# A change to a kernel

A Trainium2 kernel in raw Bass. Each change is traced through the code before it is run; then its result is given, and at the end why.

## The inputs

The reference program's inputs, by name, type and shape:

~~~text
L0_attn_x: float32 [2, 1024, 128]
L0_attn_Wqkv: float32 [128, 384]
L0_attn_Wo: float32 [128, 128]
L0_ffn_sg: float32 [352, 128]
L0_ffn_su: float32 [352, 128]
L0_ffn_sd: float32 [128, 352]
L0_ffn_rg: float32 [7, 352, 128]
L0_ffn_ru: float32 [7, 352, 128]
L0_ffn_rd: float32 [7, 128, 352]
L0_ffn_wr: float32 [7, 128]
L0_ffn_rb: float32 [7]
L1_attn_ln_gamma: float32 [128]
L1_attn_ln_beta: float32 [128]
L1_attn_W_qkv: float32 [384, 128]
L1_attn_b_qkv: float32 [384]
L1_attn_W_out: float32 [128, 128]
L1_attn_b_out: float32 [128]
L1_ffn_wq: float32 [128, 128]
L1_ffn_wk: float32 [128, 128]
L1_ffn_wv: float32 [128, 128]
L1_ffn_wp: float32 [128, 128]
L1_ffn_wo: float32 [128, 128]
L1_ffn_ln1_g: float32 [128]
L1_ffn_ln1_b: float32 [128]
L1_ffn_ln2_g: float32 [128]
L1_ffn_ln2_b: float32 [128]
L1_ffn_sel_w: float32 [128, 32]
L1_ffn_keys: float32 [32, 128, 128]
L1_ffn_values: float32 [32, 128, 128]
~~~

## The kernel

This version passes the check below. Parts that the changes do not touch are left out, as marked.

~~~python
from contextlib import ExitStack, contextmanager
import numpy as np
import concourse.bass as bass
from concourse import mybir
from concourse.alu_op_type import AluOpType as ALU
F32 = mybir.dt.float32
F32R = mybir.dt.float32r
BF16 = mybir.dt.bfloat16
ACT = mybir.ActivationFunctionType
AX = mybir.AxisListType
P = 128
NB, L = 2, 1024
# ... lines 13 to 16 left out
NG = TT // GT
# ... lines 18 to 25 left out
NE0, FI = 8, 352
FCH = [(0, 128), (128, 128), (256, 96)]
NE1 = 32
SLOTS = 4
# ... lines 30 to 41 left out
class Steps:
    def __init__(self, eng, sem):
        self.eng, self.sem, self.base, self.k, self.i, self.per = eng, sem, 0, 0, None, 0
    def now(self):
        return self.base + self.k if self.i is None else self.base + self.i * self.per + self.k
    def __call__(self, ins):
        ins.then_inc(self.sem, 1)
        self.k += 1
    def settle(self):
        self.eng.wait_ge(self.sem, self.now())
    @contextmanager
    def loop(self, trips, per):
        self.base, self.k, self.per = self.base + self.k, 0, per
        with self.eng.Fori(0, trips) as i:
            self.i = i
            yield i
        assert self.k == per, (self.k, per)
        self.base, self.k, self.i = self.base + trips * per, 0, None
def two_layers(nc, A, out):
    with ExitStack() as ctx:
# ... lines 62 to 67 left out
        def sem(name):
            return ctx.enter_context(nc.semaphore(name))
# ... lines 70 to 76 left out
        g_dram = nc.dram_tensor("g_dram", [NE1, TT * P], F32)
# ... lines 78 to 89 left out
        w_rt1 = sb("w_rt1", [P, NE1])
# ... lines 91 to 120 left out
        lg, lg2 = (BIG[:, k * 1024:k * 1024 + TT * (NE1 + 8)].rearrange("p (t x) -> p t x", t=TT) for k in range(2))
        gate = BIG[:, 2048:2048 + TT * NE1].rearrange("p (t x) -> p t x", t=TT)
        GTs = BIG[0:NE1, 4096:4096 + TT * P]
        m8 = sb("m8", [P, TT, 8])
        rp = sb("rp", [P, TT, 8])
        sm = sb("sm", [P, 2, TT])
        nil = sb("nil", [P, 1])
        gb = [Qs[:].rearrange("p s t -> p (s t)")[:, k * TT * P:(k + 1) * TT * P] for k in range(2)] + \
            [Ks[:].rearrange("p s t -> p (s t)")[:, TT * P:2 * TT * P]]
        wg = Ks[:].rearrange("p s t -> p (s t)")[:, 0:4 * FI].rearrange("p (s a f) -> p s a f", s=2, a=2)
        wd = Ks[:].rearrange("p s t -> p (s t)")[:, 4 * FI:4 * FI + 6 * P].rearrange("p (s c f) -> p s c f", s=2, c=3)
        h0 = BIG[:, 0:3 * GW].rearrange("p (c t) -> p c t", c=3)
        h0p = BIG_r[:, 3 * GW:15 * GW].rearrange("p (r a c t) -> p r a c t", r=2, a=2, c=3)
        sg = SRC[:].rearrange("p t d -> p (t d)")[:, 0:3 * GW].rearrange("p (c t) -> p c t", c=3)
        xw = rt
        xwp = [t[:].rearrange("p (a t) -> p a t", a=2) for t in (Eh, El)]
        wgp = [t.rearrange("p (r k f) -> p r k f", r=2, k=2) for t in (
            PR_r[:, 2:4, :].rearrange("p a t -> p (a t)")[:, 0:4 * FI],
            Vt_r[:].rearrange("p n k d -> p (n k d)")[:, 0:4 * FI])]
        wdp = rope_r[:].rearrange("p a t -> p (a t)")[:, 0:12 * P]\
            .rearrange("p (a r c f) -> p a r c f", a=2, r=2, c=3)
        we = Ks[:].rearrange("p s t -> p (s t)")[:, 0:4 * P].rearrange("p (s a f) -> p s a f", s=2, a=2)
        XTh, XTl = (t[:].rearrange("p a t -> p (a t)") for t in (Ah, Al))
        wsp = PR_r[:, 2:4, :].rearrange("p a (s k r f) -> p (a s) k r f", s=2, k=2, r=2)
        hf, hhi, hlo = (t[:, 4 * k * GW:4 * (k + 1) * GW].rearrange("p (a t) -> p a t", a=4)
                        for k, t in enumerate((BIG, BIG_r, BIG_r)))
        acc = PR[:].rearrange("p a (b t) -> p (a b) t", b=2)[:, 0:NG, :]
        x_in = [sem(f"x_in{g}") for g in range(NG)]
        w_in, rope_in, c_in = map(sem, "w_in rope_in c_in".split())
        stage = {e: sem(f"stage_{e}") for e in ("sp", "act", "pool", "pe", "dve")}
        own_dve, own_pool, own_act = sem("own_dve"), sem("own_pool"), sem("own_act")
        rs_in, rs_ok, rs_out, src_ok, xadd_ok = map(sem, "rs_in rs_ok rs_out src_ok xadd_ok".split())
        at_in = [sem(f"at_in{s}") for s in range(2)]
        atn_ok, wo_ok, var_ok, sd_ok, xn_ok, xT_ok, xs_ok, xs_used = map(
            sem, "atn_ok wo_ok var_ok sd_ok xn_ok xT_ok xs_ok xs_used".split())
        proj_ok, split_k, stq_out, stk_out, v_ok, xres = map(
            sem, "proj_ok split_k stq_out stk_out v_ok xres".split())
        qin_ok = sem("qin_ok")
        kin_ok, split_q, lgt_ok, ex_in, ex_ok, gate_ok, gtp_ok, gt_ok = map(
            sem, "kin_ok split_q lgt_ok ex_in ex_ok gate_ok gtp_ok gt_ok".split())
        w_out_ok = sem("w_out_ok")
        wp_in, table_in, table_split, wsplit = map(sem, "wp_in table_in table_split wsplit".split())
        qk_in = [sem(f"qk_in{s}") for s in range(SLOTS)]
        m_in = [sem(f"m_in{s}") for s in range(SLOTS)]
        o_out = [sem(f"o_out{s}") for s in range(2)]
        v_ready, s_done, max_done, mt_done, mt_copied = map(
            sem, "v_ready s_done max_done mt_done mt_copied".split())
        st_done, exp_done, pv_done, o_copied = map(
            sem, "st_done exp_done pv_done o_copied".split())
        pad_in, khi_ok, qhi_ok = map(sem, "pad_in khi_ok qhi_ok".split())
        ws_in = [sem(f"ws_in{s}") for s in range(2)]
        prep_ps, prep_mul, prep_add, prep_split = map(sem, "prep_ps prep_mul prep_add prep_split".split())
        rs_done, rmax, rexp, rt_done, rev_a, rev_d, rpv = map(
            sem, "rs_done rmax rexp rt_done rev_a rev_d rpv".split())
        ro_copied = sem("ro_copied")
        rv_ready = sem("rv_ready")
        ew_in = [sem(f"ew_in{s}") for s in range(2)]
        gb_in = [sem(f"gb_in{s}") for s in range(3)]
        gt_ok_a, gt_out, hlo_ok_d = map(sem, "gt_ok_a gt_out hlo_ok_d".split())
# ... lines 180 to 185 stand in the diff
        y_out = sem("y_out")
        block = ctx.enter_context(nc.Block())
        N_CONST = 7
        def meet(eng, me, k):
            if k not in MEETINGS:
                return
            k = MEETINGS.index(k) + 1
            eng.sem_inc(stage[me], 1)
            for other in stage:
                if other != me:
                    eng.wait_ge(stage[other], k)
        BACK = [2, 4, 6, 7]
        RING = [0, 1, 7]
        MEETINGS = [3, 4, 9, 10]
        STARTS = {"sp": o_out, "pe": [st_done, rt_done, rpv], "act": [rev_a, ro_copied], "dve": [rev_d]}
        def start(eng, me):
            for signal in STARTS[me]:
                eng.sem_inc(signal, 1)
        def count(n):
            return max(n, 0) if isinstance(n, int) else n
        @block.sync
        def _(e):
            start(e, "sp")
            x_t = A["x"].rearrange("(t p) d -> p t d", p=P)
            for g in range(NG):
                e.dma_start(X[:, GT * g:GT * g + GT, :], x_t[:, GT * g:GT * g + GT, :]).then_inc(x_in[g], 16)
                if g == 0:
                    e.dma_start(ident[:], A["ident"]).then_inc(w_in, 16)
                    e.dma_start(w_qkv[:, 0, :], A["w_qkv"][:, 0, :]).then_inc(w_in, 16)
            e.dma_start(rope[:], A["rope"]).then_inc(rope_in, 16)
            for d, src, w in ((q_stack, 0, L), (k_stack, 1, L), (w_stack, 0, 2 * P)):
                e.dma_start(d[:, MROW:KR, :], A["pad"][src:src + 1, :, 0:w].broadcast_to([NH, KR - MROW, w]))\
                    .then_inc(pad_in, 16)
            loads = [(w_qkv[:, 1:3, :], A["w_qkv"][:, 1:3, :]), (w_out[:], A["w_out"]), (cols[:], A["cols"]),
                     (rows[:], A["rows"]), (rel[:], A["rel"][:, 1:3, :]), (w_rt0[:], A["w_rt0"]), (w_rt1[:], A["w_rt1"])]
            for dst, src in loads:
                e.dma_start(dst, src).then_inc(c_in, 16)
            assert len(loads) == N_CONST
            def q_out(a, g):
                b, half = g // 2, g % 2
                if a == 0:
                    e.wait_ge(split_q, g + 1)
                else:
                    e.wait_ge(qin_ok, 4 * a + g + 1)
                d = q_stack[b * H:(b + 1) * H, :, half * GW:(half + 1) * GW]
                for c in range(TERMS):
                    e.dma_start(d[:, c * DH:(c + 1) * DH, :], hl[:, 0, Q_PARTS[c], :].bitcast(F32)).then_inc(stq_out, 16)
            def k_out(a, g):
                b, half = g // 2, g % 2
                if a == 0:
                    e.wait_ge(split_k, g + 1)
                else:
                    e.wait_ge(kin_ok, 4 * a + g + 1)
                d = k_stack[b * H:(b + 1) * H, :, half * GW:(half + 1) * GW]
                for c in range(TERMS):
# ... lines 241 to 265 left out
            def attention(a):
# ... lines 267 to 285 left out
                with e.Fori(0, NH // SLOTS - 1) as i:
# ... lines 287 to 300 left out
            def relative_attention():
                def position(i, s, last):
# ... lines 303 to 306 left out
                    if not last:
                        load_rel(n + 2, s)
                with e.Fori(0, NH // 2 - 1) as i:
# ... lines 310 to 321 left out
            def load_expert(k, x, s):
                if k == 0:
                    e.dma_start(wg[:, s, :, :], A["gu"][bass.ds(x, 1)].rearrange("x p a f -> (x p) a f"))\
                        .then_inc(ew_in[s], 16)
                    e.dma_start(wd[:, s, :, :], A["dn"][bass.ds(x, 1)].rearrange("x p c f -> (x p) c f"))\
                        .then_inc(ew_in[s], 16)
                else:
                    e.dma_start(we[:, s, :, :], A["kv"][bass.ds(x, 1)].rearrange("x p a f -> (x p) a f"))\
                        .then_inc(ew_in[s], 16)
# ... lines 331 to 340 left out
            def experts(k):
# ... lines 342 to 345 left out
                for x in range([NE0, NE1][k] - 2):
# ... lines 347 to 349 left out
                    if slots <= y < [NE0, NE1][k]:
                        e.wait_ge([xw_ok, hf_ok][k], NG * (y - slots) + NG)
                        load_gate(y, y % slots)
                if k == 1:
                    e.wait_ge(hf_ok, NG * (NE1 - 1 - slots) + NG)
                    load_gate(NE1 - 1, (NE1 - 1) % slots)
# ... lines 356 to 411 left out
        def _(e):
# ... lines 413 to 420 left out
            def front(f):
                a = {1: 0, 3: 1, 4: 2}.get(f)
                a2 = {0: 0, 2: 1, 3: 2}.get(f)
                def gates(g):
                    for t in range(GT):
                        m = transpose(PS[0:NE1, g, t * P:(t + 1) * P], gate[:, GT * g + t, :])
# ... lines 427 to 439 left out
                for g in range(NG):
# ... lines 441 to 458 left out
                    else:
                        w, ne = (w_rt0[:, 0:NE0 - 1], NE0 - 1) if f == 1 else (w_rt1[:], NE1)
                        for t in range(GT):
                            c = (GT * g + t) * NE1
# ... lines 463 to 468 left out
            def attention(a):
# ... lines 470 to 481 left out
                def turned(n, s, x):
                    if x < 3:
                        e.wait_ge(exp_done, 16 * (HB + n) + (1, 2, 2)[x])
                    elif x == 6:
                        e.wait_ge(mt_copied, HB + n + (1 if isinstance(n, int) and n == NH - 1 else 2))
# ... lines 487 to 492 left out
                def values(n, s, kt):
                    e.wait_ge(exp_done, 2 + 16 * (HB + n) + 2 * kt + 2)
                    if kt == 0:
                        e.wait_ge(v_ready, HB + n + 1)
                        if not (isinstance(n, int) and HB + n == 0):
# ... lines 498 to 502 left out
                def position(n, block, s, first=False, ahead=True, rows_next=True):
                    s2 = (s + 2) % SLOTS
                    e.wait_ge(m_in[s], 32 * (NH // SLOTS * a + block + 1))
                    for kt in range(QT):
# ... lines 507 to 512 left out
                        if kt < 2 and not first:
# ... lines 514 to 535 left out
                position(0, 0, 0, first=True)
                with e.Fori(0, NH // SLOTS - 1) as i:
# ... lines 538 to 543 left out
            def relative_attention():
                def prep(n, s, p):
                    if p == 0:
                        e.wait_ge(ws_in[s], 16 * (n // 2 + 1) if isinstance(n, int) else 16 * (n[0] + 1))
                        e.wait_ge(qk_in[s], 64 * (16 + 1 + (n // 2 if isinstance(n, int) else n[0])))
                    num = n if isinstance(n, int) else n[1]
# ... lines 550 to 567 left out
                def position(i, s, last):
                    n = 2 * i + s
                    end = last and s == 1
# ... lines 571 to 601 left out
                with e.Fori(0, NH // 2 - 1) as i:
# ... lines 603 to 615 left out
            def experts0():
                zero_acc(0)
                x_parts = (XTh, XTl)
                def down(v, par, tg, c):
                    lo, w = FCH[c]
                    e.wait_ge(lo_ok, 3 * v + c + 1)
                    m = three(bank(4 + tg), [wdp[0:w, par, r, c, :] for r in range(2)],
                              [h0p[0:w, r, tg % 2, c, :] for r in range(2)], False)
                    if c == 2:
                        m.then_inc(dn_ok, 1)
                def up(place, par, tg, c, k):
# ... lines 627 to 629 left out
                    three(PS[0:w, (6 * tg + place) % 4, :], [wgp[par][:, r, k, lo:lo + w] for r in range(2)], h, True)\
                        .then_inc([g_ps, u_ps][k], 1)
                def unit(x, par, tg, first, last):
                    v = NG * x + tg
                    if tg == 0:
                        e.wait_ge(w0_ok, x + 1)
                    e.wait_ge(h_ok, count(3 * v - 2))
                    up(0, par, tg, 0, 0)
                    e.wait_ge(h_ok, count(3 * v - 1))
                    up(1, par, tg, 1, 0)
                    par2, tg2 = (par, tg - 1) if tg else (1 - par, NG - 1)
                    before = not (first and tg == 0)
                    if before:
                        down(v - 1, par2, tg2, 0)
                    e.wait_ge(sg_ok, count(3 * v))
                    e.wait_ge(xlo_ok, v + 1)
                    up(2, par, tg, 0, 1)
                    if before:
                        down(v - 1, par2, tg2, 1)
                    e.wait_ge(h_ok, count(3 * v))
                    up(3, par, tg, 1, 1)
                    e.wait_ge(sg_ok, 3 * v + 1)
                    up(4, par, tg, 2, 0)
                    if before:
                        down(v - 1, par2, tg2, 2)
                    e.wait_ge(sg_ok, 3 * v + 2)
                    up(5, par, tg, 2, 1)
                for tg in range(NG):
                    unit(0, 0, tg, True, False)
                with e.Fori(0, NE0 // 2 - 1) as i:
                    for s in range(2):
                        for tg in range(NG):
                            unit(2 * i + 1 + s, 1 - s, tg, False, False)
                for tg in range(NG):
                    unit(NE0 - 1, 1, tg, False, True)
                for c in range(3):
                    down(NG * NE0 - 1, 1, NG - 1, c)
            def experts1():
                zero_acc(1)
                def values(s, tg):
                    three(bank(4 + tg), [wsp[:, s, 1, r, :] for r in range(2)], (hhi[:, tg, :], hlo[:, tg, :]), False)\
                        .then_inc(val_ok, 1)
# ... lines 672 to 676 left out
                def unit(i, s, tg):
                    x = SLOTS * i + s
                    v = NG * x + tg
                    early = isinstance(v, int) and v < 3
                    if tg == 0:
                        e.wait_ge(wsp_ok, x + 1)
                    if not (isinstance(v, int) and v < NG):
                        e.wait_ge(hf_ok, v - 3)
                    cols_ = slice(tg * GW, (tg + 1) * GW)
                    three(bank(tg), [wsp[:, s, 0, r, :] for r in range(2)],
                          (XTh[:, cols_], XTl[:, cols_]), True).then_inc(key_ps, 1)
                    if not early:
                        low_ready(x if tg == 3 else x - 1, (tg + 1) % NG)
                        values(s if tg == 3 else (s - 1) % SLOTS, (tg + 1) % NG)
                for s in range(SLOTS):
                    for tg in range(NG):
                        unit(0, s, tg)
                with e.Fori(0, NE1 // SLOTS - 1) as i:
                    for s in range(SLOTS):
                        for tg in range(NG):
                            unit(i + 1, s, tg)
                for tg in range(1, NG):
                    low_ready(NE1 - 1, tg)
# ... lines 700 to 716 left out
        def _(e):
# ... lines 718 to 723 left out
            def layernorm(src, dst, before, done):
                for t in range(GT):
                    own(e.bn_stats(st[:, t, :], src[:, t, :]))
                own.settle()
                for t in range(GT):
                    own(e.bn_aggr(mv[:, t, :], st[:, t, :]))
                own.settle()
# ... lines 731 to 735 left out
                own.settle()
# ... lines 737 to 743 left out
            def front(f):
# ... lines 745 to 753 left out
                def rows_in(g):
# ... lines 755 to 761 left out
                    if a is not None:
# ... lines 763 to 769 left out
                        own.settle()
                    if f in (2, 3):
                        layernorm(xg, sg_, u, src_ok)
                        own.settle()
# ... lines 774 to 788 left out
            def project(f, a2, g):
# ... lines 790 to 793 left out
                if f == 0:
# ... lines 795 to 799 left out
                    own.settle()
# ... lines 801 to 806 left out
                    own.settle()
# ... lines 808 to 830 left out
                own.settle()
                if g + 1 == NG:
                    e.wait_ge(v_ok, 4 * (a2 + 1))
            def route(f):
                m = f == 4
                ne, top = (NE1, 4) if m else (NE0 - 1, 2)
# ... lines 837 to 839 left out
                own.settle()
                own(e.memset(gate[:, :, 0:1], 1.0))
                own.settle()
# ... lines 843 to 847 left out
                if not m:
                    own(e.tensor_tensor(lg2[:, :, 0:ne], ps, rows[:, 2, 0:ne].unsqueeze(1).broadcast_to([P, TT, ne]),
                                        ALU.add))
                    own.settle()
                    own(e.tensor_reduce(sm[:, 0, :], lg2[:, :, 0:ne], AX.X, ALU.max))
                    own.settle()
# ... lines 854 to 856 left out
                    own.settle()
                    own(e.reciprocal(sm[:, 1, :], sm[:, 0, :]))
                    own.settle()
                    own(e.tensor_tensor(val, val, each(sm[:, 1, :]), ALU.mult))
                    own.settle()
                else:
# ... lines 863 to 865 left out
                    own.settle()
                    own(e.reciprocal(val, val))
                    own.settle()
                own.settle()
                for t in range(TT):
                    own(e.max(m8[:, t, :], lg[:, t, 0:ne + 8]))
                own.settle()
                own(e.tensor_copy(rp[:, :, 0:top], m8[:, :, 0:top]))
                own.settle()
                for t in range(TT):
                    own(e.match_replace(lg2[:, t, 0:ne + 8], rp[:, t, :], lg[:, t, 0:ne + 8], 0.0))
                own.settle()
                g0 = gate[:, :, 0:ne] if m else gate[:, :, 1:ne + 1]
                own(e.tensor_tensor(g0, val, lg2[:, :, 0:ne], ALU.subtract))
                own.settle()
                if not m:
                    own(e.tensor_reduce(sm[:, 0, :], g0, AX.X, ALU.add))
                    own.settle()
                    own(e.reciprocal(sm[:, 1, :], sm[:, 0, :]))
                    own.settle()
                    own(e.tensor_tensor(g0, g0, each(sm[:, 1, :]), ALU.mult))
                    own.settle()
                e.sem_inc(gate_ok, 1)
                for g in range(0, NG, 2):
                    e.wait_ge(gtp_ok, NG * m + g + 1)
                    e.tensor_copy(GTs[:, g * GW:(g + 1) * GW], PS[0:NE1, g, :]).then_inc(gt_ok, 1)
                e.wait_ge(gt_ok, 2 * (1 + m))
            def attention(a):
                HB = NH * a
                if a == 0:
                    e.wait_ge(c_in, 16 * N_CONST)
                    e.sem_inc(max_done, 2)
                def row_max(n, s, qt):
                    e.wait_ge(s_done, 8 * (HB + n) + qt + 1)
                    e.tensor_reduce(M[:, s, qt:qt + 1], PS[:, 2 + 2 * (qt % 2):4 + 2 * (qt % 2), :]
                                    .rearrange("p a b -> p (a b)"), AX.X, ALU.max, negate=True).then_inc(max_done, 1)
                with e.Fori(0, NH // SLOTS) as i:
                    for s in range(SLOTS):
                        for qt in range(QT):
                            row_max(SLOTS * i + s, s, qt)
                row_sums(a, 0)
            def relative_attention():
                def prep(n, s, p):
                    e.wait_ge(prep_ps, 4 * n + p + 1)
                    e.wait_ge(prep_add, 2 * n + p // 2)
                    e.tensor_tensor(tA[:, p % 2, :], bank(6), rel[:, p % 2, (p // 2) * GW:(p // 2 + 1) * GW],
                                    ALU.mult).then_inc(prep_mul, 1)
                def row_max(n, s, qt):
                    e.wait_ge(rs_done, 8 * n + qt + 1)
                    e.tensor_reduce(M[:, s, qt:qt + 1], PS[:, 2 * (qt % 2):2 * (qt % 2) + 2, :]
                                    .rearrange("p a b -> p (a b)"), AX.X, ALU.max, negate=True).then_inc(rmax, 1)
                def position(i, s, last):
                    n = 2 * i + s
                    end = last and s == 1
                    for qt in range(QT):
                        u = 8 * n + qt
                        if qt < 7:
                            row_max(n, s, qt + 1)
                        elif not end:
                            row_max(n + 1, 1 - s, 0)
                        e.wait_ge(rt_done, 1 + u + 1)
                        if qt == 0:
                            e.wait_ge(rpv, 1 + n)
                        e.tensor_copy(PQ[:, 4:8, qt * P:(qt + 1) * P], PS[:, 5, :].rearrange("p (k q) -> p k q", k=4))\
                            .then_inc(rev_d, 1)
                        if 2 <= qt < 6 and not end:
                            prep(n + 1, 1 - s, qt - 2)
                for p in range(4):
                    prep(0, 0, p)
                row_max(0, 0, 0)
                with e.Fori(0, NH // 2 - 1) as i:
                    for s in range(2):
                        position(i, s, False)
                position(NH // 2 - 1, 0, True)
                row_sums(2, 0)
                position(NH // 2 - 1, 1, True)
            def zero_acc():
# ... lines 943 to 954 stand in the diff
                def gated(v, x, par, tg, k):
                    if tg == 0:
                        e.wait_ge(gb_in[par], 16 * (k + 1))
                    e.wait_ge(xlo_ok, count(v - 1))
                    e.tensor_tensor(xw[:, tg % 2, :], XT[:, tg * GW:(tg + 1) * GW], gb[par][:, tg * GW:(tg + 1) * GW],
                                    ALU.mult).then_inc(xw_ok, 1)
                def unit(x, par, tg, k, last):
                    v = NG * x + tg
                    if not (last and tg == NG - 1):
                        if tg < NG - 1:
                            gated(v + 1, x, par, tg + 1, k)
                        else:
                            gated(v + 1, x + 1, 1 - par, 0, k)
                    for c, (lo, w) in enumerate(FCH):
                        e.wait_ge(u_ps, 3 * v + c + 1)
                        e.wait_ge(sg_ok, 3 * v + c + 1)
                        e.wait_ge(lo_ok, count(3 * v - 2 + c))
# ... lines 972 to 983 stand in the diff
                for tg in range(NG):
# ... lines 985 to 1006 stand in the diff
                    if not (isinstance(v, int) and v < NG):
                        if tg == NG - 1:
                            e.wait_ge(hlo_ok_d, x)
                        else:
                            e.wait_ge(hlo_ok, (NG - 1) * (x - 1) + tg + 1)
                    e.scalar_tensor_tensor(hf[:, tg, :], bank(tg), 0.0, gb[third[0]][:, tg * GW:(tg + 1) * GW],
# ... lines 1013 to 1025 stand in the diff
                for g in range(NG):
                    e.tensor_copy(acc[:, g, :], bank(4 + g)).then_inc(acc_ok, 1)
            def back_in(k, g):
                e.wait_ge(wo_ok, [4, 16][k] + g + 1)
                xg = X[:, GT * g:GT * g + GT, :].rearrange("p t d -> p (t d)")
                e.tensor_tensor(xg, xg, bank(BACK[g]), ALU.add).then_inc(xres, 1)
                e.wait_ge(xres, 4 * k + g + 1)
            def front2():
                back(0)
                front(2)
            def front3():
                e.wait_ge(wp_in, 16)
                own(e.tensor_copy(wpp[:, 0, :], wp32))
                own.settle()
                e.tensor_tensor(wpp[:, 1, :], wp32, wpp[:, 0, :].bitcast(F32), ALU.subtract).then_inc(wsplit, 1)
                front(3)
            plan = [lambda: front(0), lambda: attention(0), lambda: front(1), experts0, front2,
                    lambda: attention(1), front3, relative_attention, lambda: front(4), experts1]
            for k, run in enumerate(plan):
                run()
                meet(e, "dve", k + 1)
            back(1)
            for g in range(NG):
                back_in(1, g)
        @block.scalar
        def _(e):
            start(e, "act")
            norms = [0]
            def front(f):
                a2 = {0: 0, 2: 1, 3: 2}.get(f)
                def projected(g):
                    if a2 is None or g < 0:
                        return
                    b, half = g // 2, g % 2
                    pr = 5 * g if f == 0 else 20 + 12 * (a2 - 1) + 3 * g
                    if f == 0:
                        e.wait_ge(kin_ok, g + 1)
                        e.wait_ge(stk_out, 16 * TERMS * g)
                        e.activation(hl[:, 1, 0, :], kin[half], ACT.Copy).then_inc(khi_ok, 1)
                        e.wait_ge(qin_ok, g + 1)
                        e.wait_ge(stq_out, 16 * TERMS * g)
                        e.activation(hl[:, 0, 0, :], qk[:, 0, :], ACT.Copy).then_inc(qhi_ok, 1)
                    else:
                        e.wait_ge(proj_ok, pr + 1)
                        e.wait_ge(stk_out, 16 * TERMS * (4 * a2 + g))
                        if f == 2:
                            e.activation(hl[:, 1, 0, :], bank(3), ACT.Identity, bias=cols[:, 3:4]).then_inc(khi_ok, 1)
                        else:
                            e.activation(hl[:, 1, 0, :], bank(3), ACT.Copy).then_inc(khi_ok, 1)
                        e.wait_ge(proj_ok, pr + 2)
                        e.wait_ge(stq_out, 16 * TERMS * (4 * a2 + g))
                        if f == 2:
                            e.activation(hl[:, 0, 0, :], bank(1), ACT.Identity, bias=cols[:, 2:3]).then_inc(qhi_ok, 1)
                        else:
                            e.activation(hl[:, 0, 0, :], bank(1), ACT.Copy, scale=SCALE).then_inc(qhi_ok, 1)
                    if f != 2:
                        e.wait_ge(proj_ok, pr + (5 if f == 0 else 3))
                        e.activation(Vt[:, H * b:H * b + H, half * GT:half * GT + GT, :]
                                     .rearrange("p h t d -> p t h d"),
                                     PS[:, 5, :].rearrange("p (t h d) -> p t h d", t=GT, h=H), ACT.Copy)\
                            .then_inc(v_ok, 1)
                for g in range(NG):
# ... lines 1088 to 1095 left out
                    if f < 2:
                        e.activation(xTs[:], bank(0), ACT.Copy).then_inc(xs_ok, 1)
# ... lines 1098 to 1102 left out
                if f == 1:
                    e.wait_ge(ex_in, 1)
                    e.activation(lg[:, :, 0:NE0 - 1], lg[:, :, 0:NE0 - 1], ACT.Exp).then_inc(ex_ok, 1)
                if f == 4:
                    e.wait_ge(ex_in, 2)
                    e.activation(lg[:, :, 0:NE1], PS[:, 7, :].rearrange("p (t x) -> p t x", t=TT), ACT.Exp, scale=-1.0)\
                        .then_inc(ex_ok, 1)
                if f in (1, 4):
                    for g in range(1, NG, 2):
                        e.wait_ge(gtp_ok, NG * (f // 4) + g + 1)
                        e.activation(GTs[:, g * GW:(g + 1) * GW], PS[0:NE1, g, :], ACT.Copy).then_inc(gt_ok_a, 1)
                    e.wait_ge(gt_ok_a, 2 * (f // 4) + 2)
            def attention(a):
                HB = NH * a
                def evacuate(n, s, pairs):
                    e.wait_ge(pv_done, 4 + 8 * (HB + n + 1))
                    e.wait_ge(o_out[s % 2], 1 + 16 * (16 * a + pairs))
                    e.activation(Ob[:, s % 2, :], PS[:, 6, 0:256], ACT.Copy).then_inc(o_copied, 1)
                def max_copy(n, s):
                    e.wait_ge(mt_done, HB + n + 1)
                    e.activation(MT[:, s, :], PS[0:QT, RING[1], 0:P], ACT.Copy).then_inc(mt_copied, 1)
                def position(n, s, pairs, first=False, rows_next=True):
                    for x in range(16):
                        kt, qh = x // 2, x % 2
                        if x == 4:
                            if not first:
                                evacuate(n - 1, (s - 1) % SLOTS, pairs)
                            if rows_next:
                                max_copy(n + 1, (s + 1) % SLOTS)
                        e.wait_ge(st_done, 1 + 16 * (HB + n) + x + 1)
                        if qh == 0:
                            e.wait_ge(pv_done, 8 * (HB + n) + kt + 1)
                        e.activation(PR[:, kt % 4, qh * GW:(qh + 1) * GW], bank(RING[(x if x < 4 else x + 1) % 3]),
                                     ACT.Exp, scale=SCALE).then_inc(exp_done, 1)
                e.wait_ge(c_in, 16 * N_CONST)
                max_copy(0, 0)
                position(0, 0, 0, first=True)
                with e.Fori(0, NH // SLOTS - 1) as i:
                    for s in range(1, SLOTS + 1):
                        position(SLOTS * i + s, s % SLOTS, 2 * i + (s - 1) // 2)
                for s in range(1, SLOTS):
                    position(NH - SLOTS + s, s, NH // 2 - 2 + (s - 1) // 2, rows_next=s < 3)
                evacuate(NH - 1, 3, NH // 2 - 1)
            def relative_attention():
                def exp(n, s, qt, k):
                    e.wait_ge(rmax, k + 1)
                    e.wait_ge(rt_done, 1 + k - 1) if not isinstance(k, int) or k >= 1 else None
                    e.activation(PR[:, qt % 2, :], PS[:, 2 * (qt % 2):2 * (qt % 2) + 2, :]
                                 .rearrange("p a b -> p (a b)"), ACT.Exp, bias=M[:, s, qt:qt + 1]).then_inc(rexp, 1)
                def position(i, s, last):
                    n = 2 * i + s
                    end = last and s == 1
                    for qt in range(QT):
                        u = 8 * n + qt
                        e.wait_ge(rt_done, 1 + u + 1)
                        if qt == 0:
                            e.wait_ge(rpv, 1 + n)
                        e.activation(PQ[:, 0:4, qt * P:(qt + 1) * P], PS[:, 4, :].rearrange("p (k q) -> p k q", k=4),
                                     ACT.Copy).then_inc(rev_a, 1)
                        if qt < 7:
                            exp(n, s, qt + 1, u + 1)
                        elif not end:
                            exp(n + 1, 1 - s, 0, u + 1)
                    e.wait_ge(rpv, 1 + n + 1)
                    e.wait_ge(o_out[s], 1 + 16 * (16 * 2 + i))
                    e.activation(Ob[:, s, :], PS[:, 7, 0:256], ACT.Copy).then_inc(ro_copied, 1)
                exp(0, 0, 0, 0)
                with e.Fori(0, NH // 2 - 1) as i:
                    for s in range(2):
                        position(i, s, False)
                for s in range(2):
                    position(NH // 2 - 1, s, True)
            def experts0():
                def high(v, tg, c):
                    w = FCH[c][1]
                    e.wait_ge(h_ok, 3 * v + c + 1)
                    e.wait_ge(dn_ok, count(v - 1))
                    e.activation(h0p[0:w, 0, tg % 2, c, :], h0[0:w, c, :], ACT.Copy).then_inc(hi_ok, 1)
                def high_x(v, tg):
# ... lines 1182 to 1188 stand in the diff
                        e.wait_ge(g_ps, 3 * v + c + 1)
                        e.wait_ge(h_ok, count(3 * v - 2 + c))
                        e.activation(sg[0:w, c, :], PS[0:w, (6 * tg + [0, 1, 4][c]) % 4, :], ACT.Silu).then_inc(sg_ok, 1)
                    gate(0)
                    if not (first and tg == 0):
                        high(v - 1, (tg - 1) % NG, 2)
                    gate(1)
                    if not (last and tg == NG - 1):
                        high_x(v + 1, (tg + 1) % NG)
# ... lines 1198 to 1212 stand in the diff
                    e.wait_ge(hf_ok, v + 1)
# ... lines 1214 to 1229 stand in the diff
                run()
                meet(e, "act", k + 1)
        @block.gpsimd
        def _(e):
            own = Steps(e, own_pool)
            own(e.memset(nil[:], 0.0))
            own(e.memset(Va[:], 0.0))
            own.settle()
            own(e.memset(Va[:, :, :, DH:DH + 1], 1.0))
            own.settle()
            def copy(dst, src):
                zeros = nil[:, 0:1]
                for _ in range(len(src.shape) - 2):
                    zeros = zeros.unsqueeze(1)
                return e.tensor_tensor(dst, src, zeros.broadcast_to(list(src.shape)), ALU.add)
            def front(f):
                def residual(g):
                    if f not in (2, 3) or g >= NG:
                        return
                    xg = X[:, GT * g:GT * g + GT, :]
                    e.wait_ge(src_ok, 4 * (f - 2) + g + 1)
                    ins = e.tensor_tensor(xg, xg, SRC[:, GT * g:GT * g + GT, :], ALU.add)
                    if f == 2:
                        own(ins)
                        own.settle()
                        ins = e.tensor_tensor(xg, xg, rows[:, 1, :].unsqueeze(1).broadcast_to([P, GT, P]), ALU.add)
                    ins.then_inc(xadd_ok, 1)
                if f == 3:
                    e.wait_ge(table_in, 16)
                    own(copy(Eh[:], PR[:, 3, :]))
                    own.settle()
                    e.tensor_tensor(El[:], PR[:, 3, :], Eh[:].bitcast(F32), ALU.subtract).then_inc(table_split, 1)
                residual(0)
                for g in range(NG):
                    residual(g + 1)
                    if f == 0:
                        e.wait_ge(khi_ok, g + 1)
                        e.tensor_tensor(hl[:, 1, 1, :], kin[g % 2], hl[:, 1, 0, :].bitcast(F32), ALU.subtract)\
                            .then_inc(split_k, 1)
                        e.wait_ge(qhi_ok, g + 1)
                        e.tensor_tensor(hl[:, 0, 1, :], qk[:, 0, :], hl[:, 0, 0, :].bitcast(F32), ALU.subtract)\
                            .then_inc(split_q, 1)
                    elif f in (1, 4):
                        e.wait_ge(xs_ok, 4 * f + g + 1)
                        cols_ = slice(g * GW, (g + 1) * GW)
                        if f == 1:
                            own(copy(XT[:, cols_], xTs[:]))
                        own(copy(XTh[:, cols_], xTs[:]))
                        own.settle()
                        e.tensor_tensor(XTl[:, cols_], xTs[:], XTh[:, cols_].bitcast(F32), ALU.subtract)\
                            .then_inc(xs_used, 1)
                if f in (1, 4):
                    e.wait_ge(xs_used, [4, 8][f == 4])
            def value_slot(n, s, ready):
                copy(Va[:, s, :, 0:DH], Vt[:, bass.ds(n, 1), :, :].rearrange("p n k d -> p (n k) d"))\
                    .then_inc(ready, 1)
            def attention(a):
# ... lines 1287 to 1290 left out
                with e.Fori(0, NH // SLOTS - 1) as i:
# ... lines 1292 to 1295 left out
            def relative_attention():
                def add(n, s, h):
# ... lines 1298 to 1302 left out
                    own.settle()
# ... lines 1304 to 1310 left out
                with own.loop(NH // 2 - 1, 4) as i:
# ... lines 1312 to 1319 left out
            def experts0():
# ... lines 1321 to 1329 left out
                def unit(x, tg, first, last):
                    v = NG * x + tg
                    if not (first and tg == 0):
                        low(v - 1, (tg - 1) % NG, 2)
                    if not (last and tg == NG - 1):
                        low_x(v + 1, (tg + 1) % NG)
                    low(v, tg, 0)
                    low(v, tg, 1)
                low_x(0, 0)
                for tg in range(NG):
                    unit(0, tg, True, False)
                with e.Fori(0, NE0 // 2 - 1) as i:
                    for s in range(2):
                        for tg in range(NG):
                            unit(2 * i + 1 + s, tg, False, False)
                for tg in range(NG):
                    unit(NE0 - 1, tg, False, True)
                low(NG * NE0 - 1, NG - 1, 2)
            def experts1():
                with e.Fori(0, NE1 // SLOTS) as i:
# ... lines 1350 to 1359 left out
SHAPES = {
    "x": ([TT * P, P], F32), "ident": ([P, P], F32), "w_qkv": ([P, 3, 5 * P], F32),
    "rope": ([P, 2, L], F32), "w_out": ([P, 3, P], F32), "cols": ([P, 8], F32), "rows": ([P, 3, P], F32),
    "rel": ([P, 3, L], F32), "w_rt0": ([P, 8], F32), "w_rt1": ([P, NE1], F32),
    "wpT": ([P, 2 * P], F32), "pad": ([2, KR - MROW, L], F32),
    "gu": ([NE0, P, 2, FI], F32), "dn": ([NE0, P, 3, P], F32), "kv": ([NE1, P, 2, P], F32),
}
def layout(i):
# ... lines 1368 to 1383 left out
    rb[0:NE0 - 1] = i["L0_ffn_rb"]
    rows = np.broadcast_to(np.stack([b1[2 * P:3 * P], i["L1_attn_b_out"], rb])[None], (P, 3, P))
    w_rt0 = np.zeros((P, 8), np.float32)
    w_rt0[:, 0:NE0 - 1] = i["L0_ffn_wr"].T
# ... lines 1388 to 1391 left out
    dn = np.zeros((NE0, P, 3, P), np.float32)
# ... lines 1393 to 1420 left out
~~~

## The check

Each version is built for the chip and then run in the instruction-level simulator with its race detector on. The run must end, and the outputs must be finite and agree with the reference within bounds. A version can fail by a data race, a semaphore race, a deadlock, NaN or inf, wrong values, a read of memory that it has not written, or a refusal by the build. The simulator fills memory that was never written with NaN and refuses most reads of bytes that still belong to an earlier tile.

## Change 1, to the kernel above

~~~diff
--- before.py
+++ after.py
@@ -180,6 +180,7 @@
         acc_zero = sem("acc_zero")
         g_ps, u_ps, xw_ok, sg_ok, h_ok, dn_ok, acc_ok = map(
             sem, "g_ps u_ps xw_ok sg_ok h_ok dn_ok acc_ok".split())
+        whi_ok = sem("whi_ok")
         w0_ok, xhi_ok, xlo_ok, hi_ok, lo_ok = map(sem, "w0_ok xhi_ok xlo_ok hi_ok lo_ok".split())
         key_ps, hf_ok, hhi_ok, hlo_ok, wsp_ok, val_ok = map(
             sem, "key_ps hf_ok hhi_ok hlo_ok wsp_ok val_ok".split())
@@ -943,12 +944,8 @@
                 e.memset(acc[:, 0, :], 0.0).then_inc(acc_zero, 1)
             def experts0():
                 zero_acc()
-                def weights(x, par, k):
-                    e.wait_ge(ew_in[par], 32 * (k + 1))
-                    e.wait_ge(dn_ok, count(NG * (x - 1)))
-                    own(e.tensor_copy(wgp[par][:, 0], wg[:, par]))
-                    own(e.tensor_copy(wdp[:, par, 0], wd[:, par]))
-                    own.settle()
+                def weights(x, par):
+                    e.wait_ge(whi_ok, x + 1)
                     own(e.tensor_tensor(wgp[par][:, 1], wg[:, par], wgp[par][:, 0].bitcast(F32), ALU.subtract))
                     e.tensor_tensor(wdp[:, par, 1], wd[:, par], wdp[:, par, 0].bitcast(F32), ALU.subtract)\
                         .then_inc(w0_ok, 1)
@@ -972,12 +969,12 @@
                         e.tensor_tensor(h0[0:w, c, :], PS[0:w, (6 * tg + [2, 3, 5][c]) % 4, :], sg[0:w, c, :],
                                         ALU.mult).then_inc(h_ok, 1)
                         if c == 1 and tg == 1 and not last:
-                            weights(x + 1, 1 - par, k)
-                weights(0, 0, 0)
+                            weights(x + 1, 1 - par)
+                weights(0, 0)
                 gated(0, 0, 0, 0, 0)
                 for tg in range(NG):
                     unit(0, 0, tg, 0, False)
-                with own.loop(NE0 // 2 - 1, 6) as i:
+                with own.loop(NE0 // 2 - 1, 2) as i:
                     for s in range(2):
                         for tg in range(NG):
                             unit(2 * i + 1 + s, 1 - s, tg, i + 1, False)
@@ -985,22 +982,18 @@
                     unit(NE0 - 1, 1, tg, 0, True)
             def experts1():
                 e.memset(acc[:, 0, :], 0.0).then_inc(acc_zero, 1)
-                def weights(x, s, k):
-                    e.wait_ge(ew_in[s % 2], 16 * (NE0 + k + 1))
-                    if not (isinstance(x, int) and x < SLOTS):
-                        e.wait_ge(val_ok, NG * (x - SLOTS + 1))
-                    own(e.tensor_copy(wsp[:, s, :, 0, :], we[:, s % 2]))
-                    own.settle()
+                def weights(x, s):
+                    e.wait_ge(whi_ok, NE0 + x + 1)
                     e.tensor_tensor(wsp[:, s, :, 1, :], we[:, s % 2], wsp[:, s, :, 0, :].bitcast(F32), ALU.subtract)\
                         .then_inc(wsp_ok, 1)
                 def low(x):
                     e.wait_ge(hhi_ok, NG * x + NG)
                     e.tensor_tensor(hlo[:, NG - 1, :], hf[:, NG - 1, :], hhi[:, NG - 1, :].bitcast(F32), ALU.subtract)\
                         .then_inc(hlo_ok_d, 1)
-                def unit(x, s, tg, third, turn, last=False):
+                def unit(x, s, tg, third, last=False):
                     v = NG * x + tg
                     if tg == 1 and not (last and s == SLOTS - 1):
-                        weights(x + 1, (s + 1) % SLOTS, turn)
+                        weights(x + 1, (s + 1) % SLOTS)
                     e.wait_ge(key_ps, v + 1)
                     if tg == 0:
                         e.wait_ge(gb_in[third[0]], 16 * third[1])
@@ -1013,13 +1006,13 @@
                                            ALU.max, ALU.mult).then_inc(hf_ok, 1)
                     if tg == 0 and not (isinstance(v, int) and v == 0):
                         low(x - 1)
-                weights(0, 0, 0)
+                weights(0, 0)
                 for x in range(SLOTS):
                     for tg in range(NG):
-                        unit(x, x, tg, (x % 3, 4 + x // 3 + 1 if x % 3 < 2 else x // 3 + 1), (x + 1) // 2)
+                        unit(x, x, tg, (x % 3, 4 + x // 3 + 1 if x % 3 < 2 else x // 3 + 1))
                 for x in range(SLOTS, NE1):
                     for tg in range(NG):
-                        unit(x, x % SLOTS, tg, (x % 3, 4 + x // 3 + 1 if x % 3 < 2 else x // 3 + 1), (x + 1) // 2, x >= NE1 - SLOTS)
+                        unit(x, x % SLOTS, tg, (x % 3, 4 + x // 3 + 1 if x % 3 < 2 else x // 3 + 1), x >= NE1 - SLOTS)
                 low(NE1 - 1)
             def back(k):
                 e.wait_ge([dn_ok, val_ok][k], NG * [NE0, NE1][k])
@@ -1182,7 +1175,12 @@
                     e.wait_ge(xw_ok, v + 1)
                     e.wait_ge(u_ps, count(3 * v - 3))
                     e.activation(xwp[0][:, tg % 2, :], xw[:, tg % 2, :], ACT.Copy).then_inc(xhi_ok, 1)
-                def unit(x, tg, first, last):
+                def weights(x, par, k):
+                    e.wait_ge(ew_in[par], 32 * (k + 1))
+                    e.wait_ge(dn_ok, count(NG * (x - 1)))
+                    e.activation(wgp[par][:, 0], wg[:, par], ACT.Copy)
+                    e.activation(wdp[:, par, 0], wd[:, par], ACT.Copy).then_inc(whi_ok, 1)
+                def unit(x, tg, first, last, par, k):
                     v = NG * x + tg
                     def gate(c):
                         w = FCH[c][1]
@@ -1198,15 +1196,18 @@
                     high(v, tg, 0)
                     gate(2)
                     high(v, tg, 1)
+                    if tg == 0 and not last:
+                        weights(x + 1, 1 - par, k)
+                weights(0, 0, 0)
                 high_x(0, 0)
                 for tg in range(NG):
-                    unit(0, tg, True, False)
+                    unit(0, tg, True, False, 0, 0)
                 with e.Fori(0, NE0 // 2 - 1) as i:
                     for s in range(2):
                         for tg in range(NG):
-                            unit(2 * i + 1 + s, tg, False, False)
+                            unit(2 * i + 1 + s, tg, False, False, 1 - s, i + 1)
                 for tg in range(NG):
-                    unit(NE0 - 1, tg, False, True)
+                    unit(NE0 - 1, tg, False, True, 1, 0)
                 high(NG * NE0 - 1, NG - 1, 2)
             def experts1():
                 def high(v, tg):
@@ -1214,16 +1215,27 @@
                     if not (isinstance(v, int) and v < NG):
                         e.wait_ge(val_ok, v - NG + 1)
                     e.activation(hhi[:, tg, :], hf[:, tg, :], ACT.Copy).then_inc(hhi_ok, 1)
-                def unit(i, s, tg):
+                def weights(x, s, k):
+                    e.wait_ge(ew_in[s % 2], 16 * (NE0 + k + 1))
+                    if not (isinstance(x, int) and x < SLOTS):
+                        e.wait_ge(val_ok, NG * (x - SLOTS + 1))
+                    e.activation(wsp[:, s, :, 0, :], we[:, s % 2], ACT.Copy).then_inc(whi_ok, 1)
+                def unit(i, s, tg, last=False):
                     v = NG * (SLOTS * i + s) + tg
                     high(v, tg)
+                    if tg == 1 and not (last and s == SLOTS - 1):
+                        weights(SLOTS * i + s + 1, (s + 1) % SLOTS, 2 * i + (s + 1) // 2)
+                weights(0, 0, 0)
                 for s in range(SLOTS):
                     for tg in range(NG):
                         unit(0, s, tg)
-                with e.Fori(0, NE1 // SLOTS - 1) as i:
+                with e.Fori(0, NE1 // SLOTS - 2) as i:
                     for s in range(SLOTS):
                         for tg in range(NG):
                             unit(i + 1, s, tg)
+                for s in range(SLOTS):
+                    for tg in range(NG):
+                        unit(NE1 // SLOTS - 1, s, tg, True)
             plan = [lambda: front(0), lambda: attention(0), lambda: front(1), experts0, lambda: front(2),
                     lambda: attention(1), lambda: front(3), relative_attention, lambda: front(4), experts1]
             for k, run in enumerate(plan):
~~~

### Trace

**Step 1. The hunks in order.**
- Semaphores: adds `whi_ok`.
- DVE `experts0.weights`: drops the `ew_in` and `dn_ok` waits, the two `tensor_copy` calls into `wgp[par][:, 0]` and `wdp[:, par, 0]`, and a settle. It waits `whi_ok >= x + 1` instead.
- DVE `experts0` callers: `k` is dropped, and `own.loop(..., 6)` becomes 2.
- DVE `experts1.weights`: drops the `ew_in` and `val_ok` waits and the copy into `wsp[:, s, :, 0, :]`. It waits `whi_ok >= NE0 + x + 1`. `turn` is gone from `unit` and its calls.
- ACT `experts0`: gains `weights` (two Copy activations, `whi_ok` on the second), called once up front and at the end of each `tg == 0` unit but the last expert's.
- ACT `experts1`: gains `weights` into `wsp`, called once up front and after `high` when `tg == 1`. The last four experts are peeled out of the `Fori`.

**Step 2. `own` counts.** In DVE `experts0`, `weights` now calls `own` once, for `wgp[par][:, 1]`. The printed lines of `gated` and `unit` call it nowhere else. One loop trip covers two experts, so two increments, and `per` is 2. The assert `self.k == per` holds. The value 6 was three calls for each of two experts, which agrees.

**Step 3. Operands of the new activations.** `wgp[par][:, 0]` is [P, 2, FI] and `wg[:, par]` is [P, 2, FI]. `wdp[:, par, 0]` and `wd[:, par]` are [P, 3, P]. `wsp[:, s, :, 0, :]` and `we[:, s % 2]` are [P, 2, P]. All lie in SBUF, which ScalarE reads and writes. The same Copy into a split's high half appears in `high`. No PSUM bank is touched, and the Trainium skill (ScalarE: Activation LUTs) puts copy in every table set, so no wrong table is selected.

**Step 4. Indices in ACT `experts0`.** The call inside `unit(x)` is `weights(x + 1, 1 - par, k)`.
- x = 0, par 0, k 0: loads expert 1, slot 1, `ew_in[1] >= 32`. Correct.
- Loop i = 0, s = 0: x = 1, par 1, k 1: expert 2, slot 0, `ew_in[0] >= 64`. Correct, since expert 2 is the second use of slot 0.
- Loop i = 2, s = 1: x = 6, par 0, k 3: expert 7, slot 1, `ew_in[1] >= 128`. Correct.
- x = 7 has `last` true, so no call.

The phase makes 8 increments of `whi_ok`, and DVE's last wait there is `whi_ok >= 8`.

**Step 5. Can ACT block in `experts0`?** At the end of `unit(x, 0)`, with v = 4x, it waits `dn_ok >= 4x`. That is met by `down(v - 1, ..., 2)`, which PE issues after `up(4, ...)` of the same unit. PE needs `sg_ok >= 3v + 1` for that `up`, given by ACT's `gate(0)`. The `down` needs `lo_ok >= 3(v - 1) + 3`, which the GpSimd `low(v - 1, ..., 2)` gives after ACT's `high(v - 1, ..., 2)`, issued before `gate(1)`. All of these precede `weights` on ACT, so the wait can be met.

DVE asks for `whi_ok >= x + 2` in `unit(x, 1)` after its c = 1 product. ACT has by then only needed `h_ok >= 3v + 2` with v = 4x, from DVE's previous unit. There is no cycle here.

**Step 6. Are the dropped waits still covered in `experts0`?** DVE's write of `wgp[par][:, 1]` must follow PE's last read of that slot. ACT waits `dn_ok` before it increments `whi_ok`, and DVE waits `whi_ok`, so the order carries over. The DMA data arrives under ACT's `ew_in` wait and reaches DVE by the same chain.

Only the second activation increments `whi_ok`, while DVE also reads the first one's output. The Trainium skill (PSUM) calls the ScalarE queue strict FIFO, and the increment fires on the completion of an instruction behind the first. No printed line contradicts that. The reload waits in lines 331 to 349 are left out.

**Step 7. `experts1`, semaphore constants.** Each `ew_in` slot ends `experts0` at 4 × 32 = 128 = 16 × NE0. In ACT `unit(i, s)`, `weights` gets x = 4i + s + 1 and k = 2i + (s + 1) // 2 = x // 2. For x = 1, slot 1 needs 16 × 9; for x = 2, slot 0 needs 16 × 10. Both match.

The `Fori(0, NE1 // SLOTS - 2)` has 6 trips, for experts 4 to 27, and the peeled part has 28 to 31. The total of 32 is right, and x = 31 makes no further call.

**Step 8. `experts1`, first trips of DVE against ACT.** Is the moved call placed before its consumer needs it?

DVE's `unit`, with `tg == 1`, begins:
`if tg == 1 and not (last and s == SLOTS - 1): weights(x + 1, (s + 1) % SLOTS)`
and only afterwards reaches `e.wait_ge(key_ps, v + 1)` and the `scalar_tensor_tensor` with `.then_inc(hf_ok, 1)`.

ACT's `unit` runs `high(v, tg)` first, whose opening line is `e.wait_ge(hf_ok, v + 1)`. Only then, at `tg == 1`, does it call `weights`.

By hand:
- ACT `weights(0, 0, 0)`: `whi_ok` goes 8 to 9.
- DVE `weights(0, 0)`: waits `whi_ok >= 9`, passes, `wsp_ok` = 1.
- PE `unit(0, 0, 0)`: `key_ps` = 1. DVE `unit` x = 0, tg = 0: `hf_ok` = 1.
- ACT `high(0, 0)`: waits `hf_ok >= 1`, passes.
- DVE x = 0, tg = 1: `weights(1, 1)` waits `whi_ok >= 8 + 1 + 1 = 10`. It stands at 9.
- ACT x = 0, tg = 1: `high(1, 1)` waits `hf_ok >= 2`. It stands at 1.

The tenth `whi_ok` comes only from ACT's `weights(1, 1, 0)`, which sits behind `high(1, 1)`. The second `hf_ok` comes only from DVE's tg = 1 product, which sits behind `weights(1, 1)`. Each engine waits on the other.

**Step 9. Can anything else break the cycle?** `STARTS` lists `o_out`, `st_done`, `rt_done`, `rpv`, `rev_a`, `ro_copied` and `rev_d`; neither `hf_ok` nor `whi_ok` is there. No other printed line increments either one, and `hf_ok` is not used in `experts0`. Both waits stand in program order on their own queues, so neither engine can pass them. In the old code DVE's `weights` waited on `ew_in`, on `val_ok` of an older expert and, by the settle, on its own copy, none of which depended on the current `hf_ok`.

**Step 10. Weighing.** The `experts0` part holds under tracing. The `experts1` cycle is met on every schedule at expert 0, tg = 1, whatever the data. The forecast is a hang: DVE stuck on `whi_ok >= 10` and ACT on `hf_ok >= 2`, with the other engines stalling behind them.

Verdict before the run: it deadlocks (chance of passing: 3 in 100).

### Result

The version deadlocked.

~~~text
DeadlockException: Deadlock detected!
simulate(): machine quiescent with 14 timeline(s) still parked — deadlock:
  Core 0: DVE waits for ACT, ACT waits for DVE.
  The program has branches, so an instruction said to be still to come may never run.
  Core 0: DVE is stuck at I-7400 (TensorTensor, kernel.py:987): whi_ok (Sem203) is 9 and must be >= 10. ACT I-10163 (Activation, kernel.py:1222) would add 1, but comes 1 instruction after I-10161, where ACT is stuck; 10 more instructions would add to it.
  Core 0: ACT is stuck at I-10161 (Activati
~~~

## Trying a fix

Step 8 found this fault. DVE's I-7400, stuck with `whi_ok` at 9 of 10, is `weights(1, 1)`; ACT's I-10161 is `high(1, 1)`, its own line cut. Issuing ACT's `weights` before `high` at `tg == 1` supplies the tenth count.

~~~diff
--- before.py
+++ after.py
@@ -1223,7 +1223,7 @@
                 def unit(i, s, tg, last=False):
                     v = NG * (SLOTS * i + s) + tg
-                    high(v, tg)
                     if tg == 1 and not (last and s == SLOTS - 1):
                         weights(SLOTS * i + s + 1, (s + 1) % SLOTS, 2 * i + (s + 1) // 2)
+                    high(v, tg)
                 weights(0, 0, 0)
                 for s in range(SLOTS):
~~~

ACT's `weights(x + 1, ...)` now needs only `hf_ok` of tg = 0, which DVE gives before it waits on `whi_ok`. Its `val_ok >= NG * (x - 2)` is met in PE `unit` 4x - 6, well before key 4x + 1, so no new cycle appears. All counts stay. The remaining risk is the left-out reload waits; the single increment behind two activations in `experts0` the run already passed without a reported race. Chance of passing: 90 in 100.

The patched version passed the check.

The pass confirms that ACT's copy ahead of `high` cures the fault; the patched version was not run on a chip. ACT's `high` at `tg == 1` gives up some freedom: it now sits behind the copy's `ew_in` and `val_ok` waits. "needs only `hf_ok` of tg = 0" omits `ew_in[s % 2]`, whose reload waits stand in left-out lines. The PE argument also rests on the left-out `low_ready`. Moving DVE's `weights` call behind its product would also break this cycle, by the same trace; that version was not run.

## Why change 1 failed

The rule comes from the code: an engine meets its waits in program order, so no wait ahead of an increment may need something that the consumer issues behind its own wait for that increment. Before the change, DVE made the high half itself, and its `weights` needed nothing from ACT's current unit. The Trainium skill (PSUM) states that ACT and DVE queues are strict FIFO, so a chip would hang too (not run).

The trace in hindsight. The forecast was right, and by the real cause. Step 8 decided it by its hand run, and step 9 closed the other sources of increments.

One sentence in step 5 is too narrow: when DVE asks for `whi_ok` in `unit(x, 1)`, ACT has needed from DVE not only `h_ok >= 3v + 2` but also `xw_ok >= v + 2`, in `high_x(v + 1, ...)`. That increment too comes from DVE's previous unit, by `gated(v + 1, ...)`, so the step's conclusion of no cycle stands.

Step 6 left the reload waits in lines 331 to 349 open. The patched version keeps the single `whi_ok` increment for two activations, and the check accepted it.

To carry over. When a copy moves to another engine and a semaphore between the two engines replaces the consumer's wait on its own copy, compare where the producer issues it with where the consumer waits, and check that no wait ahead of the producer needs something the consumer issues after its own wait.
